# A change to a kernel

A Trainium2 kernel in raw Bass. Each change is traced through the code before it is run; then its result is given, and at the end why.

## The inputs

From the reference program:

~~~python
kernel_name = 'mk_gnn_resnorm_d4_gnn_r64_6934a2'
~~~

The reference program's inputs, by name, type and shape:

~~~text
x: float32 [100000, 64]
src: int32 [50000]
dst: int32 [50000]
edge_weight: float32 [50000]
edge_weight1: float32 [50000, 1]
L0_gnn_W0: float32 [6, 64, 128]
L0_gnn_b0: float32 [128]
L0_gnn_W1: float32 [6, 128, 64]
L0_gnn_b1: float32 [64]
L1_gnn_W_sl: float32 [64, 64]
L1_gnn_b_sl: float32 [64]
L1_gnn_W_sr: float32 [64, 64]
L1_gnn_Wg_l: float32 [64, 256]
L1_gnn_bg_l: float32 [256]
L1_gnn_Wg_r: float32 [64, 256]
L1_gnn_bg_r: float32 [256]
L1_gnn_att: float32 [4, 64]
L1_gnn_b_gat: float32 [64]
L1_gnn_gamma: float32 [64]
L1_gnn_beta: float32 [64]
L2_gnn_W: float32 [64, 64]
L2_gnn_root: float32 [64, 64]
L2_gnn_bias: float32 [64]
L3_gnn_W: float32 [64, 256]
L3_gnn_att_src: float32 [4, 64]
L3_gnn_att_dst: float32 [4, 64]
L3_gnn_bias: float32 [256]
L3_gnn_dense_w: float32 [256, 64]
L3_gnn_dense_b: float32 [64]
~~~

## The kernel

This version passes the check below. Parts that the changes do not touch are left out, as marked.

~~~python
import concourse.bass as bass
from concourse import mybir
from concourse.alu_op_type import AluOpType as ALU
from contextlib import ExitStack
F32 = mybir.dt.float32
I32 = mybir.dt.int32
ACT = mybir.ActivationFunctionType
AX = mybir.AxisListType
N = 100000
E = 50000
D = 64
HID = 128
HOPS = 5
HEADS = 4
P = 128
T = 391
C = T + 1
K8 = 8
NG = C // K8
RP = P * C
BLOCK = P * K8
DB = 98
CB = N
XW = D + 2
XL = D + HEADS
RING = 6
# ... lines 27 to 34 left out
class Sem:
    def __init__(self, handle, base):
        self.handle, self.base = handle, base
    def __call__(self, n):
        return self.handle, self.base + n
class Paced:
    def __init__(self, steps):
        self.steps = steps
        self.number = next(steps, None)
    def to(self, n):
        while self.number is not None and self.number < n:
            self.number = next(self.steps, None)
    def end(self):
        self.to(1 << 30)
class Staggered:
    def __init__(self, chains, apart):
        self.chains, self.apart = [Paced(c) for c in chains], apart
    def to(self, n):
        while True:
            at = [(c.number + i * self.apart, i) for i, c in enumerate(self.chains) if c.number is not None]
            if not at or min(at)[0] >= n:
                return
            c = self.chains[min(at)[1]]
            c.to(c.number + 1)
    def end(self):
        self.to(1 << 30)
# ... lines 61 to 66 left out
def over(a, n):
    return a.rearrange("p (k a) -> p k a", a=1).to_broadcast([P, a.shape[-1], n])
def bass_gnn_resnorm(nc, x, src, dst, edge_weight, edge_weight1, W0, b0, W1, b1, W_sl, b_sl, W_sr, Wg_l, bg_l,
# ... lines 70 to 73 left out
    def sem(name, total):
        if name not in handles:
            handles[name], counted[name] = nc.alloc_semaphore(name), 0
        s = Sem(handles[name], counted[name])
        counted[name] += total
        return s
    def dram(name, shape, dt=F32):
        return nc.dram_tensor(name, shape, dt, kind="Internal").ap()
    def sb(ctx, name, shape, dt=F32):
# ... lines 83 to 85 left out
    x66_rows = x66.rearrange("(n a) b -> n (a b)", a=XW // 2)
    xc = dram("xc", (RP, D))
    hop = [xc] + [dram(f"hop{k}", (RP, D)) for k in range(1, HOPS)]
    ytab = [dram(f"y{k}", (RP, D)) for k in range(HOPS + 1)]
    utab = [None] + [dram(f"u{k}", (RP, D)) for k in range(1, HOPS)] + [ytab[HOPS]]
# ... lines 91 to 94 left out
    PS = [stack.enter_context(nc.psum_tensor(f"bank{b}", [P, 512], F32)) for b in range(8)]
# ... lines 96 to 100 left out
    srci = sb(stack, "src_index", [P, C], I32)
    comb = sb(stack, "row_of_source", [P, C], I32)
    scat = sb(stack, "node_to_write", [P, C], I32)
    found = sb(stack, "place_of_source", [P, C], I32)
    go = sb(stack, "same_as_before", [P, C])
    nsame = sb(stack, "same_as_next", [P, C])
    first = sb(stack, "is_first_node", [P, C])
    final = sb(stack, "is_final_node", [P, C])
    norm = sb(stack, "norm_of_edge", [P, C])
    fnorm = sb(stack, "norm_of_first", [P, C])
# ... lines 111 to 129 left out
    def weights():
        chain, loaded, spread = sem("chain", 67), sem("weights_loaded", 0), sem("weights_spread", 0)
        with ExitStack() as ctx:
# ... lines 133 to 160 left out
            def load_weights(e):
                def put(o, i_):
                    made.append(1)
                    e.dma_start(o, i_).then_inc(loaded.handle, 16)
# ... lines 165 to 203 left out
            with nc.Block() as block:
                @block.sync
                def _(e):
# ... lines 207 to 225 left out
                def _(e):
# ... lines 227 to 232 left out
                def _(e):
# ... lines 234 to 265 left out
                def _(e):
# ... lines 267 to 275 left out
                    e.memset(wts["mean"][D:P, D:P], 1.0 / D).then_inc(chain.handle, 1)
                    e.wait_ge(*loaded(16 * LOADS))
# ... lines 278 to 327 left out
    class Work:
        def __init__(self, ctx, tag, steps, rounds, banks, names, outs, held=None, loads=1, wide=()):
            lanes = len(banks)
            self.steps, self.rounds, self.bank, self.held = steps, rounds, banks, held
            self.mine = [sum(l in self.lanes(r) for r in range(rounds)) for l in range(lanes)]
            self.chain = [sem(f"{tag}_chain{l}", steps * n) for l, n in enumerate(self.mine)]
            self.loaded = [sem(f"{tag}_loaded{l}", 16 * loads * n) for l, n in enumerate(self.mine)]
            self.stored = [[sem(f"{tag}_stored{b}{l}", 16 * k * n) for l, n in enumerate(self.mine)]
                           for b, k in enumerate(outs)]
            self.outs = outs
            self.buf = {n: [sb(ctx, f"{tag}_{n}{l}", [P, 512]) for l in range(lanes)] for n in names}
            self.out = [[sb(ctx, f"{tag}_out{b}{l}", [P, K8 * (XL if b in wide else D)]) for l in range(lanes)]
                        for b in range(len(outs))]
        def lanes(self, r):
            n = len(self.bank)
            return range(n) if self.held is None else range(min(n, self.held - n * r))
        def at(self, r, l, n):
            return self.chain[l](r * self.steps + n)
        def n(self, r, n):
            return r * self.steps + n
        def b(self, name, l):
            return self.buf[name][l][:, :]
    def turn_tensor(e, W, r, n, src_ap, loaded=False):
        yield W.n(r, n)
        for l in W.lanes(r):
            if loaded:
                e.wait_ge(*W.loaded[l](16 * (r + 1)))
# ... lines 355 to 360 left out
    def turn_scalar(e, W, r, n, into):
        yield W.n(r, n + 1)
        for l in W.lanes(r):
            e.wait_ge(*W.at(r, l, n + 1))
            e.copy(W.b(into, l), W.bank[l][0][:, :]).then_inc(W.chain[l].handle, 1)
    def unturn_vector(e, W, r, n, b, u=0):
        yield W.n(r, n + 1)
        for l in W.lanes(r):
            e.wait_ge(*W.at(r, l, n + 1))
            e.wait_ge(*W.stored[b][l](16 * (r * W.outs[b] + u)))
            e.tensor_copy(W.out[b][l][:, :], W.bank[l][0][:, :]).then_inc(W.chain[l].handle, 1)
    def unturn_sync(e, W, r, n, b, to):
        yield W.n(r, n + 2)
        for l in W.lanes(r):
            e.wait_ge(*W.at(r, l, n + 2))
            table, rows_ = to(l, r)
            e.dma_start(table, W.out[b][l][0:rows_, :]).then_inc(W.stored[b][l].handle, 16)
    def unturn_parts_tensor(e, W, r, n, name, w):
        yield W.n(r, n)
        for l in W.lanes(r):
            e.wait_ge(*W.at(r, l, n))
            for q in range(4):
                two = W.buf[name][l][:, q * P:(q + 1) * P]
# ... lines 384 to 386 left out
    def unturn_parts_vector(e, W, r, n, b, keep=None):
        yield W.n(r, n + 1)
        for l in W.lanes(r):
            e.wait_ge(*W.at(r, l, n + 1))
            e.wait_ge(*W.stored[b][l](16 * r * W.outs[b]))
            to = W.out[b][l][:].rearrange("p (k d) -> p k d", d=XL)
            parts = W.bank[l][1][:, 0:K8 * 2 * HEADS].rearrange("p (k h) -> p k h", k=K8)
# ... lines 394 to 396 left out
            e.tensor_copy(to[:, :, D:XL], parts[:, :, 0:HEADS]).then_inc(W.chain[l].handle, 1)
# ... lines 398 to 404 left out
    def act(e, W, r, n, o, i_, func, b=None, v=None, scale=1.0):
# ... lines 406 to 424 left out
    def norm_tensor(e, W, r, n, y, centred=False):
# ... lines 426 to 429 left out
    def norm_scalar(e, W, r, n, y, centred=False):
# ... lines 431 to 437 left out
    def norm_vector(e, W, r, n, o, y, centred=False, affine=False):
        n += 4 if centred else 5
        yield W.n(r, n)
        for l in W.lanes(r):
            e.wait_ge(*W.at(r, l, n))
            c = W.b(y, l) if centred else W.bank[l][1][:, :]
            e.tensor_tensor(W.b(o, l), c, W.b("tmp", l), ALU.mult).then_inc(W.chain[l].handle, 1)
# ... lines 445 to 467 left out
    def stores_end(e, W):
        for l in range(len(W.bank)):
            for b, n in enumerate(W.outs):
                e.wait_ge(*W.stored[b][l](16 * n * W.mine[l]))
# ... lines 472 to 474 left out
    def dense_load(e, W, r):
        for l in W.lanes(r):
            at, n = node_rows(2 * r + l)
            e.dma_start(W.buf["in"][l][0:n, :], x[at:at + n * K8, :].rearrange("(p k) d -> p (k d)", k=K8)
                        ).then_inc(W.loaded[l].handle, 16)
    def dense_sync(e, W, lo, hi):
        def into(tab):
# ... lines 482 to 507 left out
            yield from turn_tensor(e, W, r, U3, piece(W, "xT"))
# ... lines 509 to 513 left out
            yield from turn_tensor(e, W, r, U5, piece(W, "xT"))
# ... lines 515 to 527 left out
    def dense_vector(e, W, lo, hi):
        for r in range(lo, hi):
# ... lines 530 to 532 left out
            yield from tt(e, W, r, Y + 3, "a", "a", "xT", ALU.add)
# ... lines 534 to 536 left out
            yield from gat_vector(e, W, r, GM + 1, "xT", "yT")
            yield from unturn_vector(e, W, r, U3, 2)
            yield from tt(e, W, r, L2 + 2, "a", "a", "xT", ALU.add)
            yield from norm_vector(e, W, r, L2 + 3, "yT", "a")
            yield from unturn_parts_vector(e, W, r, U4, 3)
            yield from norm_vector(e, W, r, L3 + 2, "xT", "a", True)
            yield from unturn_vector(e, W, r, U5, 0, 1)
    ring, of_first, weighted, sums = [], [], [], []
    def stage_buffers(ctx):
        ring[:] = [sb(ctx, f"gathered{i}", [P, K8, XW]) for i in range(RING)]
        of_first[:] = [sb(ctx, f"of_first{i}", [P, K8, D]) for i in range(2)]
# ... lines 548 to 566 stand in the diff
        def gathered_of(self, g):
            return self.gathered[g % RING](16 * (K8 * (g // RING) + tiles(g)))
        def rows_of(self, g):
            lo = 2 if self.placed else 0
            return ring[g % RING][:, 0:tiles(g), lo:lo + D]
        def ended(self, g):
            return self.fixed(1) if g == NG - 1 else self.summed((g + 1) * K8)
    def gather(e, tab, index, into, top):
        return e.indirect_dma_start(out=into, out_offset=None, in_=tab,
                                    in_offset=bass.IndirectOffsetOnAxis(ap=index, axis=0), bounds_check=top,
                                    oob_is_err=False)
    def stage_gpsimd(e, st):
        for g in range(NG):
            if g >= RING and st.weight is None:
# ... lines 581 to 583 left out
            for k in range(tiles(g)):
                t = g * K8 + k
                into = ring[g % RING][:, k, 0:XW if st.placed else D]
                gather(e, st.table, st.index[:, t:t + 1], into, st.top).then_inc(st.gathered[g % RING].handle, 16)
    def stage_tensor(e, st, g, before):
        if g == 0 and before is not None:
            e.wait_ge(*before.fixed(1))
        n = tiles(g) * D
        e.wait_ge(*st.fed(g + 1))
        e.matmul(heads_bank[:, 0:n], ident[:], of_first[g % 2][:].rearrange("p k d -> p (k d)")[:, 0:n],
                 start=g == 0, stop=False).then_inc(st.headed.handle, 1)
    def carry_tensor(e, st, s):
        e.wait_ge(*st.summed(T))
        e.matmul(heads_bank[:, 0:D], link[:], s[:, K8 - 2, :], start=False, stop=True).then_inc(st.carried.handle, 1)
    def feed_vector(e, st, g, wd=None):
        n, c0 = tiles(g), g * K8
        cols = slice(c0, c0 + n)
# ... lines 601 to 615 stand in the diff
    def sum_vector(e, st, g, k, s, s_before):
        t = g * K8 + k
        m = st.rows_of(g) if st.weight is None else weighted[g % 2][:]
        if k == 0 and st.weight is not None:
            e.wait_ge(*st.weighed(g + 1))
        if t == 0:
            e.tensor_copy(s[:, 0, :], m[:, 0, :]).then_inc(st.summed.handle, 1)
            return
        e.wait_ge(*st.summed(t))
        b = s[:, k - 1, :] if k else s_before[:, K8 - 1, :]
        e.scalar_tensor_tensor(s[:, k, :], b, go[:, t:t + 1], m[:, k, :], ALU.mult, ALU.add).then_inc(st.summed.handle, 1)
    def fix_vector(e, st, s):
# ... lines 628 to 656 stand in the diff
                yield from unturn_parts_tensor(e, W, j, n, "aT", "lpair")
                yield from own_tensor(e, W, j, n + 2)
            else:
                yield from mm(e, W, j, 4, 1, [(wts["bd_l2root"][:], "xT"), (wts["bd_l2w"][:], "aT")])
                yield from norm_tensor(e, W, j, 7, "a")
                yield from unturn_parts_tensor(e, W, j, n, "aT", "g3pair")
    def mean_scalar(e, W, kind):
        for j in range(W.rounds):
            yield from turn_scalar(e, W, j, 0, "xT")
            yield from turn_scalar(e, W, j, 2, "aT")
            if kind == "h":
                yield from act(e, W, j, 5, "aT", None, ACT.Identity, b=1, v=wts["v_bsl"])
                yield from own_scalar(e, W, j, ROWS_OUT[kind] + 2)
            else:
                yield from act(e, W, j, 5, "a", None, ACT.Relu, b=1, v=wts["v_bl2"])
                yield from norm_scalar(e, W, j, 7, "a")
    def mean_vector(e, W, kind):
        for j in range(W.rounds):
            if kind == "x3":
                yield from tt(e, W, j, 6, "a", "a", "xT", ALU.add)
                yield from norm_vector(e, W, j, 7, "aT", "a")
            yield from unturn_parts_vector(e, W, j, ROWS_OUT[kind], 0, W.keep)
            if kind == "h":
                yield from own_vector(e, W, j, ROWS_OUT[kind] + 2)
    def own_tensor(e, W, r, n):
        for a in range(2):
            half, m = slice(a * D, (a + 1) * D), n + 6 * a
# ... lines 684 to 703 left out
    def own_scalar(e, W, r, n):
        for a in range(2):
# ... lines 706 to 713 left out
            for l in W.lanes(r):
                e.wait_ge(*W.at(r, l, m + 3))
                e.activation(W.buf["lin"][l][0:HEADS, :], W.bank[l][0][0:HEADS, :], ACT.Identity,
                             bias=wts["v_lin"][0:HEADS, 0:1]).then_inc(W.chain[l].handle, 1)
    def own_vector(e, W, r, n):
        for a in range(2):
            yield W.n(r, n + 6 * a + 5)
            for l in W.lanes(r):
                e.wait_ge(*W.at(r, l, n + 6 * a + 5))
                e.tensor_copy(W.keep_own(r, l)[:, a::2, :], W.bank[l][1][:, 0:4 * HEADS].rearrange("p (q h) -> p q h", h=HEADS)
                              ).then_inc(W.chain[l].handle, 1)
    def paced_sums(e, st, g, s, s_before, steps, lo, hi):
        for k in range(tiles(g)):
            sum_vector(e, st, g, k, s, s_before)
# ... lines 728 to 761 stand in the diff
        with ExitStack() as ctx:
            stage_buffers(ctx)
            wd = sb(ctx, "w_times_dis", [P, C])
            w = sb(ctx, "w", [P, C])
            own = sb(ctx, "own_place", [P, C, 2])
            xs = [sb(ctx, f"x_placed{i}", [P, K8, XW]) for i in range(3)]
            cat = [sb(ctx, f"cat{i}", [P, HOPS + 1, K8, D]) for i in range(2)]
            turned_t = [sb(ctx, f"conv_in{i}", [P, 512]) for i in range(3)]
            hid = [sb(ctx, f"hidden{i}", [P, 512]) for i in range(2)]
            ybuf = [sb(ctx, f"conv_out{i}", [P, HOPS + 1, K8, D]) for i in range(2)]
# ... lines 772 to 778 left out
            d, dnext, one, l_, dw, dc, rw, rc, rr, deg, cnt, _, r_, ipt, irest, sc = scratch[0:16]
# ... lines 780 to 783 left out
            mu = [sb(ctx, f"mean{i}", [P, K8]) for i in range(2)]
# ... lines 785 to 787 left out
            V = {n: i + 1 for i, n in enumerate(
                "cleared floats masks tests scans links turned ends carry filled sums counts over kept rooted roots "
                "rounded".split())}
            iv = sem("index_vector", len(V))
            it, ia, counted_ = sem("index_tensor", 3), sem("index_scalar", 1), sem("index_counted", 2)
            dst_in, rest_in = sem("dst_loaded", 16 * 3), sem("edges_loaded", 16 * 5)
            dense = Work(ctx, "dense", 64, DB // 2, [(PS[0], PS[1]), (PS[2], PS[3])],
                         ("in", "xT", "yT", "a", "b", "tmp"), (2, 1, 1, 1), wide=(1, 3))
            xc_put = [sem(f"xc_stored{i}", 16 * n) for i, n in enumerate(in_slots(RING, lambda g: 1))]
            xc_got = [sem(f"xc_gathered{i}", 16 * K8 * n) for i, n in enumerate(in_slots(RING, lambda g: 1))]
# ... lines 798 to 814 stand in the diff
            in_order = hops + [top] + ups
            EARLY = 30
            SLOTS = (2 + len(hops)) * NG
            LATE = (len(ups) - 1) * NG
            def early(slot):
                return -(-(slot + 1) * EARLY * 64 // SLOTS)
            def late(slot):
                return EARLY * 64 - (-(slot + 1) * (DB // 2 - EARLY) * 64 // LATE)
            def xc_gpsimd(e):
                e.wait_ge(*dst_in(48))
                for g in range(NG):
                    i = g % RING
                    e.wait_ge(*xc_put[i](16 * (g // RING)))
                    for k in range(K8):
                        t = g * K8 + k
                        gather(e, x, dsti[:, t:t + 1], ring[i][:, k, 0:D], N - 1).then_inc(xc_got[i].handle, 16)
            def place_gpsimd(e):
# ... lines 832 to 834 left out
                for t in range(T):
                    e.indirect_dma_start(out=x66, out_offset=bass.IndirectOffsetOnAxis(ap=place_at[:, t:t + 1], axis=0),
                                         in_=own[:, t, :], in_offset=None, bounds_check=N * XW // 2 - 1,
                                         oob_is_err=False).then_inc(placed.handle, 16)
            K6 = HOPS + 1
            Y_BANKS = (5, 6, 7)
            def conv_turn(e, g, m):
                n = K6 * g + m
                if m == 0:
                    e.wait_ge(*cat_in[g % 2](16 * HOPS * (g // 2 + 1)))
                    e.wait_ge(*top.ended(g))
                if n >= 2:
                    e.wait_ge(*conv["moved"](n - 1))
                two = cat[g % 2][:, m, :, :].rearrange("p k d -> p (k d)")
                for q in range(4):
                    t = e.transpose(PS[n % 2][:, q * P:(q + 1) * P], two[:, q * P:(q + 1) * P], ident[:])
                t.then_inc(conv["turned"].handle, 1)
            def conv_mult(e, g, m):
                n = K6 * g + m
                e.wait_ge(*conv["moved"](n + 1))
                if m == 0 and g:
                    e.wait_ge(*conv["biased"](2 * g))
                for a in range(2):
                    half = slice(a * D, (a + 1) * D)
                    t = e.matmul(PS[2 + a][:, :], wts["w0pair"][half, m, :], turned_t[n % 3][half, :], start=m == 0, stop=m == HOPS)
                t.then_inc(conv["mult"].handle, 1)
            def conv_moved_out(e, y):
                e.wait_ge(*conv["out_v" if y % 2 else "out_a"](y // 2 + 1))
            def conv_out(e, g):
                e.wait_ge(*conv["hidden"](2 * g + 2))
                for k in range(K8):
# ... lines 866 to 868 left out
                    e.matmul(PS[Y_BANKS[y % 3]][:, 0:K6 * D], hid[k % 2][:, (k // 2) * P:(k // 2 + 1) * P],
                             wts["w1cat"][:].rearrange("p k m -> p (k m)"), start=True,
                             stop=True).then_inc(conv["product"].handle, 1)
# ... lines 872 to 880 left out
            def conv_move(e, g, m):
                n = K6 * g + m
                e.wait_ge(*conv["turned"](n + 1))
                if n >= 3:
                    e.wait_ge(*conv["mult"](n - 2))
                e.copy(turned_t[n % 3][:, :], PS[n % 2][:, :]).then_inc(conv["moved"].handle, 1)
# ... lines 887 to 889 left out
            def conv_out_scalar(e, g):
                e.wait_ge(*y_put[g % 2](16 * K6 * (g // 2)))
                for k in range(0, K8, 2):
                    into, of = y_columns(g, k)
                    e.wait_ge(*conv["product"](K8 * g + k + 1))
                    e.copy(into, of).then_inc(conv["out_a"].handle, 1)
            def conv_out_vector(e, g):
                e.wait_ge(*y_put[g % 2](16 * K6 * (g // 2)))
                for k in range(1, K8, 2):
                    into, of = y_columns(g, k)
                    e.wait_ge(*conv["product"](K8 * g + k + 1))
                    e.tensor_copy(into, of).then_inc(conv["out_v"].handle, 1)
            def conv_scalar(e, g):
# ... lines 903 to 908 left out
                e.wait_ge(*conv["mult"](K6 * (g + 1)))
                e.wait_ge(*conv["product"](K8 * g))
                for a in range(2):
                    e.activation(hid[a][:, :], PS[2 + a][:, :], ACT.Identity,
                                 bias=wts["v_b0"][:, 0:1]).then_inc(conv["biased"].handle, 1)
            def conv_leak(e, g):
                for a in range(2):
                    e.wait_ge(*conv["biased"](2 * g + a + 1))
                    e.scalar_tensor_tensor(hid[a][:, :], hid[a][:, :], 0.01, hid[a][:, :], ALU.mult,
                                           ALU.max).then_inc(conv["hidden"].handle, 1)
# ... lines 919 to 921 left out
            def x1_scale(e, g):
                e.wait_ge(*rooted(g + 1))
                e.wait_ge(*ups[-1].stored[g % 3](16 * (g // 3)))
                e.tensor_tensor(o_buf[g % 3], v_buf[g % 2], over(rs[g % 2][:], D), ALU.mult).then_inc(ups[-1].added.handle, 1)
            def x1_rows(e, g):
                v, m, n = v_buf[g % 2], mu[g % 2], 7 * g
                e.wait_ge(*ups[-1].ended(g))
                e.wait_ge(*y_got[-1][g % 3](16 * (g // 3 + 1)))
                e.wait_ge(*xc_in_got[g % 3](16 * (g // 3 + 1)))
                if g >= 2:
                    e.wait_ge(*ups[-1].added(g - 1))
                e.tensor_tensor(v, sums[g % 3][:], y_in[g % 3], ALU.add).then_inc(x1v.handle, 1)
# ... lines 934 to 947 left out
                e.tensor_tensor(v, v, over(m[:], D), ALU.add).then_inc(x1v.handle, 1)
            with nc.Block() as block:
                @block.gpsimd
                def _(e):
# ... lines 952 to 956 left out
                    e.wait_ge(*placed(16 * T))
                    for i in range(RING):
                        e.wait_ge(*xc_put[i](16 * in_slots(RING, lambda g: 1)[i]))
                    for st, before in zip(in_order, [None] + in_order):
                        if st is ups[0]:
                            for i in range(2):
                                e.wait_ge(*y_put[i](16 * (HOPS + 1) * in_slots(2, lambda g: 1)[i]))
                        elif before is not None:
                            for i in range(3):
                                e.wait_ge(*before.stored[i](16 * in_slots(3, lambda g: 1)[i]))
                        stage_gpsimd(e, st)
                @block.sync
                def _(e):
# ... lines 970 to 975 left out
                    e.dma_start(srci[0:FULL, 0:T], whole(src)).then_inc(rest_in.handle, 16)
                    e.dma_start(srci[FULL:P, 0:REST], rest(src)).then_inc(rest_in.handle, 16)
# ... lines 978 to 995 left out
                    for g in range(NG):
# ... lines 997 to 1002 left out
                        e.dma_start(columns(xc, g), ring[i][:, :, 0:D]).then_inc(xc_put[i].handle, 16)
# ... lines 1004 to 1006 left out
                    for n, st in enumerate(hops):
                        for g in range(NG):
                            e.wait_ge(*st.ended(g))
                            e.dma_start(columns(hop[n + 1], g), sums[g % 3][:]).then_inc(st.stored[g % 3].handle, 16)
                            steps.to(early((2 + n) * NG + g))
                    steps.end()
                    def cat_load(g):
                        if g >= 2:
                            e.wait_ge(*conv["turned"](6 * (g - 1)))
                        for m in range(HOPS):
                            e.dma_start(cat[g % 2][:, m, :, :], columns(hop[m], g)).then_inc(cat_in[g % 2].handle, 16)
                    def y_store(g):
                        e.wait_ge(*conv["out_a"](4 * (g + 1)))
                        e.wait_ge(*conv["out_v"](4 * (g + 1)))
                        for k in range(HOPS + 1):
                            e.dma_start(columns(ytab[k], g), ybuf[g % 2][:, k, :, :]).then_inc(y_put[g % 2].handle, 16)
                    for i in range(3):
                        e.wait_ge(*hops[-1].stored[i](16 * in_slots(3, lambda g: 1)[i]))
# ... lines 1025 to 1031 left out
                    for i in range(2):
                        e.wait_ge(*y_put[i](16 * (HOPS + 1) * in_slots(2, lambda g: 1)[i]))
                    steps = Paced(dense_sync(e, dense, EARLY, DB // 2))
                    for n, st in enumerate(ups):
                        def y_load(g):
                            if g >= 3 and st.k:
                                e.wait_ge(*st.added(g - 2))
                            elif g >= 3:
                                e.wait_ge(*x1v(7 * (g - 3) + 4))
                            elif n:
                                e.wait_ge(*ups[n - 1].added(NG))
                            e.dma_start(y_in[g % 3], columns(ytab[st.k], g)).then_inc(y_got[n][g % 3].handle, 16)
                            if st.k == 0:
                                e.dma_start(xc_in[g % 3], columns(xc, g)).then_inc(xc_in_got[g % 3].handle, 16)
                        y_load(0)
                        y_load(1)
                        for g in range(NG):
                            if g + 2 < NG:
                                y_load(g + 2)
                            if st.k:
                                e.wait_ge(*st.added(g + 1))
                                e.dma_start(columns(utab[st.k], g), o_buf[g % 3]).then_inc(st.stored[g % 3].handle, 16)
                                steps.to(late(n * NG + g))
                            elif g:
                                e.wait_ge(*st.added(g))
                                e.dma_start(columns(x1, g - 1, CB), o_buf[(g - 1) % 3]).then_inc(st.stored[(g - 1) % 3].handle, 16)
                        if st.k == 0:
                            e.wait_ge(*st.added(NG))
                            e.dma_start(columns(x1, NG - 1, CB), o_buf[(NG - 1) % 3]).then_inc(st.stored[(NG - 1) % 3].handle, 16)
# ... lines 1061 to 1063 left out
                    for i in range(3):
                        e.wait_ge(*ups[-1].stored[i](16 * in_slots(3, lambda g: 1)[i]))
                @block.tensor
                def _(e):
# ... lines 1068 to 1074 left out
                    steps = Paced(dense_tensor(e, dense, 0, EARLY))
# ... lines 1076 to 1095 left out
                    e.wait_ge(*conv["out_a"](4 * NG))
                    e.wait_ge(*conv["out_v"](4 * NG))
                    steps = Paced(dense_tensor(e, dense, EARLY, DB // 2))
# ... lines 1099 to 1108 left out
                def _(e):
# ... lines 1110 to 1127 left out
                def _(e):
# ... lines 1129 to 1159 left out
                    e.tensor_tensor(sc[:, n], first[:, n], irest[:, n], ALU.mult).then_inc(iv.handle, 1)
# ... lines 1161 to 1167 left out
                    e.tensor_tensor(lf[:, n], l_[:, n], first[:, n], ALU.mult).then_inc(iv.handle, 1)
# ... lines 1169 to 1191 left out
                    e.scalar_tensor_tensor(cnt[:, n], first[:, n], cf[:, 1:2], cnt[:, n], ALU.mult, ALU.add).then_inc(iv.handle, 1)
# ... lines 1193 to 1199 left out
                    e.wait_ge(*iv(V["sums"]))
# ... lines 1201 to 1211 left out
                    e.wait_ge(*iv(V["over"]))
# ... lines 1213 to 1230 left out
                    for n, st in enumerate(hops):
                        for g in range(NG):
                            slot = (2 + n) * NG + g
                            feed_vector(e, st, g, wd)
                            e.wait_ge(*st.stored[g % 3](16 * (g // 3)))
                            paced_sums(e, st, g, sums[g % 3], sums[(g - 1) % 3], steps, early(slot - 1), early(slot))
                        if n == 0:
                            e.tensor_copy(d[:, 0:T], found[:, 0:T])
                            e.tensor_copy(dw[:, 0:T], srci[:, 0:T]).then_inc(combined.handle, 1)
                            e.wait_ge(*combined(1))
                            e.tensor_scalar(dc[:, 0:T], d[:, 0:T], float(ABSENT), None, ALU.is_lt)
                            e.scalar_tensor_tensor(rw[:, 0:T], d[:, 0:T], float(CB), dw[:, 0:T], ALU.add,
# ... lines 1243 to 1246 left out
                            e.tensor_tensor(comb[:, 0:T], rw[:, 0:T], dw[:, 0:T], ALU.add).then_inc(combined.handle, 1)
                    steps.end()
                    none = Paced(iter(()))
                    for g in range(NG):
                        feed_vector(e, top, g)
                        if g >= 2:
                            e.wait_ge(*conv["turned"](6 * (g - 1)))
                        paced_sums(e, top, g, cat[g % 2][:, HOPS, :, :], cat[(g - 1) % 2][:, HOPS, :, :], none, 0, 0)
                        if g >= 2:
                            conv_out_vector(e, g - 2)
                        if g:
                            conv_leak(e, g - 1)
# ... lines 1259 to 1264 stand in the diff
                            slot = n * NG + g
                            if st.k == 0 and g:
                                x1_spread(e, g - 1)
                            feed_vector(e, st, g)
                            if g >= 3 and st.k:
                                e.wait_ge(*st.added(g - 2))
                            elif g >= 3:
                                e.wait_ge(*x1v(7 * (g - 3) + 1))
                            if st.k:
                                paced_sums(e, st, g, sums[g % 3], sums[(g - 1) % 3], steps, late(slot - 1), late(slot))
                                e.wait_ge(*st.ended(g))
                                e.wait_ge(*y_got[n][g % 3](16 * (g // 3 + 1)))
                                e.wait_ge(*st.stored[g % 3](16 * (g // 3)))
                                e.tensor_tensor(o_buf[g % 3], sums[g % 3][:], y_in[g % 3], ALU.add).then_inc(st.added.handle, 1)
                                continue
                            paced_sums(e, st, g, sums[g % 3], sums[(g - 1) % 3], none, 0, 0)
                            if g:
                                x1_scale(e, g - 1)
                            x1_rows(e, g)
                        if st.k == 1:
                            steps.end()
                    x1_spread(e, NG - 1)
                    x1_scale(e, NG - 1)
# ... lines 1288 to 1319 stand in the diff
        e.wait_ge(*fv(FILL["packed"]))
        e.matmul(bank[:, 0:H2], link_end[:], own[:, :, T], start=True, stop=True).then_inc(ft.handle, 1)
    def fill_vector(e, fv, ft, parts, own_part, own, fill, last, bank, lg):
        p = lambda a, b: parts[:, :, a:b].rearrange("p c h -> p h c")
        n = slice(0, T)
        e.tensor_copy(own[:, 0:HEADS, :], p(HEADS, H2))
        e.tensor_tensor(own[:, HEADS:, :], p(0, HEADS), p(HEADS, H2), ALU.add).then_inc(fv.handle, 1)
        e.wait_ge(*fv(FILL["own"]))
        if own_part is None:
            e.scalar_tensor_tensor(own[:, HEADS:, :], own[:, HEADS:, :], 0.2, own[:, HEADS:, :], ALU.mult,
                                   ALU.max).then_inc(fv.handle, 1)
        else:
            e.tensor_tensor(own[:, HEADS:, :], own[:, HEADS:, :], own_part[:].rearrange("p c h -> p h c"),
# ... lines 1333 to 1349 left out
    def logits2(parts, own_part, lg):
# ... lines 1351 to 1359 left out
        with ExitStack() as ctx:
# ... lines 1361 to 1373 left out
            def at(l, r, n):
                return chain[l](8 * r + n)
            def got_all(i):
                return got[i % RING](16 * sum(tiles(g) for g in ORDER[i % RING:i + 1:RING]))
            def of(i, l):
                return pair[i % RING][:, 4 * l:4 * l + 4, :]
# ... lines 1380 to 1433 left out
            def spread_vector(e, i):
# ... lines 1435 to 1439 left out
                e.tensor_tensor(s[:, 0:n, :], node[i % 2][:, 0:n, :], over(mlast[:, c0:c0 + n], D), ALU.mult).then_inc(masked.handle, 1)
# ... lines 1441 to 1455 left out
            with nc.Block() as block:
                @block.sync
                def _(e):
                    def load(i):
                        if i >= 2:
                            e.wait_ge(*masked(i - 1))
                        e.dma_start(node[i % 2][:], columns(hh, ORDER[i], CB)[:, :, 0:D]).then_inc(node_in[i % 2].handle, 16)
                    e.dma_start(fixrow[:], columns(hh, NG - 1, CB)[:, K8 - 1, 0:D]).then_inc(fixed_in.handle, 16)
# ... lines 1464 to 1475 left out
                def _(e):
                    e.wait_ge(*last_moved(1))
                    for i in range(NG):
# ... lines 1479 to 1484 left out
                        for k in range(tiles(g)):
                            t = g * K8 + k
                            gather(e, hh, comb[:, t:t + 1], pair[i % RING][:, k, D:PW], CB + RP - 1).then_inc(got[i % RING].handle, 16)
                @block.tensor
                def _(e):
# ... lines 1490 to 1494 left out
                def _(e):
                    Staggered([quads_scalar(e, l) for l in range(2)], 4).end()
                @block.vector
                def _(e):
# ... lines 1499 to 1514 left out
    def logits3(parts, lg):
# ... lines 1516 to 1519 left out
        with ExitStack() as ctx:
            rows_ = [sb(ctx, f"source_row{i}", [P, K8, XL]) for i in range(RING)]
# ... lines 1522 to 1527 left out
            with nc.Block() as block:
                @block.sync
                def _(e):
# ... lines 1531 to 1537 left out
                def _(e):
                    for g in range(NG):
# ... lines 1540 to 1542 left out
                        for k in range(tiles(g)):
                            t = g * K8 + k
                            gather(e, x3, comb[:, t:t + 1], rows_[g % RING][:, k, :], CB + RP - 1).then_inc(got[g % RING].handle, 16)
                @block.tensor
                def _(e):
                    fill_tensor(e, fv, ft, own, PS[0])
                @block.vector
                def _(e):
# ... lines 1551 to 1561 left out
    def softmax_terms(lg, tiny):
# ... lines 1563 to 1566 left out
        with ExitStack() as ctx:
# ... lines 1568 to 1578 left out
            with nc.Block() as block:
                @block.tensor
                def _(e):
# ... lines 1582 to 1589 left out
                def _(e):
# ... lines 1591 to 1593 left out
                def _(e):
# ... lines 1595 to 1623 left out
                        m = e.scalar_tensor_tensor(mf[:, h, n], fence["first"][:, n], c[:, 0, h:h + 1], mf[:, h, n], ALU.add, ALU.max)
# ... lines 1625 to 1663 left out
    def attend(tab, v2, lg):
# ... lines 1665 to 1678 left out
        with ExitStack() as ctx:
# ... lines 1680 to 1693 left out
            def at(g, n):
                return lanes[g % LANES].at(g // LANES, 0, n)
            def turned_in(g):
                return at(g, 12)
            def rows_tensor(e, l):
                W = lanes[l]
                for j in range(W.rounds):
                    g = LANES * j + l
                    yield from turn_tensor(e, W, j, 0, piece(W, "raw1"), True)
                    yield W.n(j, 2)
                    e.wait_ge(*ended(g + 1))
                    for i in range(4):
                        q, c = i // 2, i % 2
                        def part(l_, n):
# ... lines 1708 to 1720 left out
                    yield from turn_tensor(e, W, j, LAST, piece(W, "aT"))
            def rows_scalar(e, l):
                W = lanes[l]
                for j in range(W.rounds):
# ... lines 1725 to 1734 left out
                    if v2:
                        e.wait_ge(*W.stored[0][0](16 * j))
# ... lines 1737 to 1750 left out
            with nc.Block() as block:
                @block.sync
                def _(e):
                    def load(g):
# ... lines 1755 to 1757 left out
                        e.dma_start(hs[l][:, 0:tiles(g), :], columns(hs_t, g)[:, 0:tiles(g), :]).then_inc(got[l].handle, 16)
                        if v2:
                            if g >= LANES:
                                e.wait_ge(*owned(g - LANES + 1))
                            e.dma_start(mine[l], columns(tab, g, CB)[:, :, 0:D]).then_inc(mine_in[l].handle, 16)
                    def load_raw(g):
# ... lines 1764 to 1767 left out
                        e.dma_start(raw[l], columns(x1 if v2 else tab, g, CB)[:, :, 0:D]).then_inc(lanes[l].loaded[0].handle, 16)
                    def store(g):
                        W = lanes[g % LANES]
                        e.wait_ge(*at(g, STEPS))
                        e.dma_start(columns(x2, g, CB), W.out[0][0][:].rearrange("p (k d) -> p k d", k=K8)
                                    ).then_inc(W.stored[0][0].handle, 16)
# ... lines 1774 to 1777 left out
                    for g in range(NG):
                        n = tiles(g)
                        e.wait_ge(*summed(g * K8 + n - 1))
                        e.dma_start(columns(srows, g), S[g % LANES][:]).then_inc(kept[g % LANES].handle, 16)
# ... lines 1782 to 1793 left out
                def _(e):
                    def first_heads():
# ... lines 1796 to 1798 left out
                        gather(e, srows, headrow[:, 0:1], head[:, :], RP - 1).then_inc(found_head.handle, 16)
# ... lines 1800 to 1816 left out
                def _(e):
                    steps = steps_of(rows_vector, e)
                    e.memset(head[:], 0.0).then_inc(cleared.handle, 1)
                    for g in range(NG):
# ... lines 1821 to 1844 left out
                        e.wait_ge(*(mine_in[l](16 * (g // LANES + 1)) if v2 else lanes[l].loaded[0](16 * (g // LANES + 1))))
# ... lines 1846 to 1860 left out
                def _(e):
                    steps_of(rows_scalar, e).end()
                @block.tensor
                def _(e):
# ... lines 1865 to 1869 left out
    def layer(kind, tab, into):
        v2 = kind == "h"
        with ExitStack() as ctx:
            lg = sb(ctx, "logits", [P, H2, C])
            with ExitStack() as inner:
                parts = sb(inner, "parts_of_row", [P, C, H2])
                if v2:
                    own_part = sb(inner, "own_part_of_row", [P, C, HEADS])
# ... lines 1878 to 1894 left out
def kernel(**inputs):
# ... lines 1896 to 1901 left out
    for name in _INS:
        a = _np.ascontiguousarray(inputs[name])
        arrays[f"in_{name}_dram"] = a
        args.append(nc.dram_tensor(f"in_{name}_dram", a.shape, _mybir.dt.from_np(a.dtype), kind="ExternalInput").ap())
    args.append(nc.dram_tensor("out_0_dram", (N, D), _mybir.dt.float32, kind="ExternalOutput").ap())
# ... lines 1907 to 1909 left out
~~~

## The check

Each version is built for the chip and then run in the instruction-level simulator with its race detector on. The run must end, and the outputs must be finite and agree with the reference within bounds. A version can fail by a data race, a semaphore race, a deadlock, NaN or inf, wrong values, a read of memory that it has not written, or a refusal by the build. The simulator fills memory that was never written with NaN and refuses most reads of bytes that still belong to an earlier tile. The race detector takes semaphore waits and drains, with what follows from them, as order. Queue order serves between TensorE's matmuls and transposes, except in the row-tile case below; on another engine it does not order a compute instruction's write after an earlier compute instruction's read, whatever the distance. It also counts as data races, when nothing orders them, two engines on one PSUM bank and 32-partition quadrant, reads included; two matmuls from different row tiles of one tiling mode into one bank and quadrant; and two Pool instructions in which different Q7 cores both read or both write the same 16 partitions, the cores being counted from each operand's start partition. A wait on an engine's compute instruction covers its earlier compute instructions. Most reads of SBUF or PSUM bytes last written under another tensor's name are refused, padding included.

## Change 1, to the kernel above

~~~diff
--- before.py
+++ after.py
@@ -548,19 +548,22 @@
         weighted[:] = [sb(ctx, f"weighted{i}", [P, K8, D]) for i in range(2)]
         sums[:] = [sb(ctx, f"sums{i}", [P, K8, D]) for i in range(3)]
     heads_bank = PS[4]
+    norm_b, fnorm_b, first_b = PS[5][:, 0:C], PS[6][:, 0:C], PS[7][:, 0:C]
     def columns(tab, g, base=0):
         return tab[base:base + RP, :].rearrange("(p c) d -> p c d", c=C)[:, g * K8:(g + 1) * K8, :]
     def in_slots(n, per):
         return [sum(per(g) for g in range(i, NG, n)) for i in range(n)]
     class Stage:
-        def __init__(self, table, top, index, weight, kind, k=0):
+        def __init__(self, table, top, index, weight, of_first, kind, k=0):
             self.table, self.top, self.index, self.weight, self.kind, self.k = table, top, index, weight, kind, k
+            self.of_first = of_first
             self.placed = kind == "placed"
             self.gathered = [sem(f"gathered{i}", 16 * n) for i, n in enumerate(in_slots(RING, tiles))]
             self.fed, self.headed = sem("first_fed", NG), sem("first_added", NG)
             self.weighed, self.summed = sem("weighed", NG if weight is not None else 0), sem("summed", T)
             self.carried, self.fixed = sem("carried", 1), sem("fixed", 1)
             self.normed = sem("normed", 2 * NG if self.placed else 0)
+            self.in_bank = sem("weights_in_bank", 1 if kind == "mean" else 0)
             self.added = sem("added", NG if kind in ("up", "mean") else 0)
             if kind in ("placed", "hop", "up"):
                 self.stored = [sem(f"rows_stored{i}", 16 * n) for i, n in enumerate(in_slots(3, lambda g: 1))]
@@ -601,15 +604,16 @@
         e.wait_ge(*st.gathered_of(g))
         rows_ = st.rows_of(g)
         if st.placed:
-            e.tensor_tensor(norm[:, cols], wd[:, cols], ring[g % RING][:, 0:n, 1], ALU.mult).then_inc(st.normed.handle, 1)
+            e.tensor_tensor(norm_b[:, cols], wd[:, cols], ring[g % RING][:, 0:n, 1], ALU.mult).then_inc(st.normed.handle, 1)
             e.tensor_copy(found[:, cols], ring[g % RING][:, 0:n, 0].bitcast(I32))
             e.wait_ge(*st.normed(2 * g + 1))
-            e.tensor_tensor(fnorm[:, cols], norm[:, cols], first[:, cols], ALU.mult).then_inc(st.normed.handle, 1)
+            e.tensor_tensor(fnorm_b[:, cols], norm_b[:, cols], first[:, cols], ALU.mult).then_inc(st.normed.handle, 1)
+            e.tensor_copy(norm[:, cols], norm_b[:, cols])
             e.wait_ge(*st.normed(2 * g + 2))
+            e.tensor_copy(fnorm[:, cols], fnorm_b[:, cols])
         if g >= 2:
             e.wait_ge(*st.headed(g - 1))
-        f = first if st.weight is None else fnorm
-        e.tensor_tensor(of_first[g % 2][:, 0:n, :], rows_, over(f[:, cols], D), ALU.mult).then_inc(st.fed.handle, 1)
+        e.tensor_tensor(of_first[g % 2][:, 0:n, :], rows_, over(st.of_first[:, cols], D), ALU.mult).then_inc(st.fed.handle, 1)
         if st.weight is not None:
             e.tensor_tensor(weighted[g % 2][:, 0:n, :], rows_, over(st.weight[:, cols], D),
                             ALU.mult).then_inc(st.weighed.handle, 1)
@@ -628,29 +632,28 @@
         e.wait_ge(*st.carried(1))
         e.tensor_reduce(s[:, K8 - 1, :], heads_bank[:, :].rearrange("p (k d) -> p d k", d=D), AX.X,
                         ALU.add).then_inc(st.fixed.handle, 1)
+    MEAN_LANES = 3
     MEAN_STEPS = {"h": 20, "x3": 15}
     ROWS_OUT = {"h": 6, "x3": 13}
-    def mean_load(e, W, tab, g):
-        j, l = g // 2, g % 2
-        if j:
-            e.wait_ge(*W.at(j - 1, l, 1))
-        e.dma_start(W.buf["raw1"][l][:].rearrange("p (k d) -> p k d", k=K8), columns(tab, g, CB)
-                    ).then_inc(W.loaded[l].handle, 16)
+    def mean_load(e, lanes, tab, g):
+        r, W = g // MEAN_LANES, lanes[g % MEAN_LANES]
+        if r:
+            e.wait_ge(*W.at(r - 1, 0, 1))
+        e.dma_start(W.buf["raw1"][0][:].rearrange("p (k d) -> p k d", k=K8), columns(tab, g, CB)
+                    ).then_inc(W.loaded[0].handle, 16)
     def mean_sync(e, W, kind, tab):
         n = ROWS_OUT[kind] + 2
-        for j in range(W.rounds):
-            yield W.n(j, n)
-            for l in W.lanes(j):
-                e.wait_ge(*W.at(j, l, n))
-                e.dma_start(columns(tab, 2 * j + l, CB), W.out[0][l][:].rearrange("p (k d) -> p k d", k=K8)
-                            ).then_inc(W.stored[0][l].handle, 16)
+        for r in range(W.rounds):
+            yield W.n(r, n)
+            e.wait_ge(*W.at(r, 0, n))
+            e.dma_start(columns(tab, MEAN_LANES * r + W.place, CB), W.out[0][0][:].rearrange("p (k d) -> p k d", k=K8)
+                        ).then_inc(W.stored[0][0].handle, 16)
     def mean_tensor(e, W, st, kind):
         n = ROWS_OUT[kind]
         for j in range(W.rounds):
             yield from turn_tensor(e, W, j, 0, piece(W, "raw1"), True)
             yield W.n(j, 2)
-            for l in W.lanes(j):
-                e.wait_ge(*st.added(2 * j + l + 1))
+            e.wait_ge(*st.added(MEAN_LANES * j + W.place + 1))
             yield from turn_tensor(e, W, j, 2, piece(W, "raw2"))
             if kind == "h":
                 yield from mm(e, W, j, 4, 1, [(wts["bd_sr"][:], "xT"), (wts["bd_sl"][:], "aT")])
@@ -728,34 +731,41 @@
             steps.to(lo + (hi - lo) * (k + 1) // K8)
         if g == NG - 1:
             fix_vector(e, st, s)
-    def means_sync(e, W, kind, tab, into):
-        steps, half = Paced(mean_sync(e, W, kind, into)), W.steps / 2
+    def mean_steps(of, lanes):
+        return Staggered([of(W) for W in lanes], lanes[0].steps / MEAN_LANES)
+    def mean_due(W, slot, part):
+        return (slot + part - 1.2) * W.steps / MEAN_LANES
+    def means_sync(e, lanes, kind, tab, into):
+        steps = mean_steps(lambda W: mean_sync(e, W, kind, into), lanes)
         for g in range(NG):
-            mean_load(e, W, tab, g)
-            steps.to(int((g - 1) * half))
+            mean_load(e, lanes, tab, g)
+            steps.to(mean_due(lanes[0], g - 1, 0))
         steps.end()
-        stores_end(e, W)
-    def means_tensor(e, st, W, kind):
-        steps, half = Paced(mean_tensor(e, W, st, kind)), W.steps / 2
+        for W in lanes:
+            stores_end(e, W)
+    def means_tensor(e, st, lanes, kind):
+        steps = mean_steps(lambda W: mean_tensor(e, W, st, kind), lanes)
         for g in range(NG):
             if g:
                 stage_tensor(e, st, g - 1, None)
-            steps.to(int((g - 1) * half))
+            steps.to(mean_due(lanes[0], g, 0))
         stage_tensor(e, st, NG - 1, None)
         carry_tensor(e, st, sums[(NG - 1) % 3])
         steps.end()
-    def means_vector(e, st, W, kind):
-        steps, half = Paced(mean_vector(e, W, kind)), W.steps / 2
+    def means_vector(e, st, lanes, kind):
+        steps = mean_steps(lambda W: mean_vector(e, W, kind), lanes)
+        e.tensor_copy(first_b, first[:]).then_inc(st.in_bank.handle, 1)
+        e.wait_ge(*st.in_bank(1))
         for g in range(NG):
-            j, l = g // 2, g % 2
+            r, W = g // MEAN_LANES, lanes[g % MEAN_LANES]
             feed_vector(e, st, g)
             if g >= 3:
                 e.wait_ge(*st.added(g - 2))
-            paced_sums(e, st, g, sums[g % 3], sums[(g - 1) % 3], steps, int((g - 2) * half), int((g - 1) * half))
+            paced_sums(e, st, g, sums[g % 3], sums[(g - 1) % 3], steps, mean_due(W, g, 0), mean_due(W, g, g < NG - 1))
             e.wait_ge(*st.ended(g))
-            if j:
-                e.wait_ge(*W.at(j - 1, l, 3))
-            e.tensor_tensor(W.buf["raw2"][l][:].rearrange("p (k d) -> p k d", k=K8), sums[g % 3][:],
+            if r:
+                e.wait_ge(*W.at(r - 1, 0, 3))
+            e.tensor_tensor(W.buf["raw2"][0][:].rearrange("p (k d) -> p k d", k=K8), sums[g % 3][:],
                             over(rcnt[:, g * K8:(g + 1) * K8], D), ALU.mult).then_inc(st.added.handle, 1)
         steps.end()
     def main():
@@ -798,17 +808,18 @@
             xs_in = [sem(f"x_in{i}", 16 * len(range(i, DB, 3))) for i in range(3)]
             xs_out = [sem(f"x_out{i}", 16 * len(range(i, DB, 3))) for i in range(3)]
             placed, combined, lned = sem("placed", 16 * T), sem("combined", 4), sem("logarithm", NG)
+            weights_back = sem("weights_in_bank", 1)
             place_at = sb(ctx, "place_to_write", [P, C], I32)
             diag = sb(ctx, "first_dst", [P, P])
-            hops = [Stage(x66_rows, N - 1, srci, norm, "placed")]
+            hops = [Stage(x66_rows, N - 1, srci, norm_b, fnorm_b, "placed")]
             for k in range(2, HOPS):
-                hops.append(Stage(hop[k - 1], RP - 1, found, norm, "hop"))
-            top = Stage(hop[HOPS - 1], RP - 1, found, norm, "top")
+                hops.append(Stage(hop[k - 1], RP - 1, found, norm_b, fnorm_b, "hop"))
+            top = Stage(hop[HOPS - 1], RP - 1, found, norm, fnorm, "top")
             conv = {n: sem("conv_" + n, per * NG) for n, per in
                     (("turned", 6), ("moved", 6), ("mult", 6), ("biased", 2), ("hidden", 2), ("product", 8), ("out_a", 4), ("out_v", 4))}
             cat_in = [sem(f"cat_loaded{i}", 16 * HOPS * n) for i, n in enumerate(in_slots(2, lambda g: 1))]
             y_put = [sem(f"y_stored{i}", 16 * (HOPS + 1) * n) for i, n in enumerate(in_slots(2, lambda g: 1))]
-            ups = [Stage(utab[k + 1], RP - 1, found, norm, "up", k) for k in range(HOPS - 1, -1, -1)]
+            ups = [Stage(utab[k + 1], RP - 1, found, norm_b, fnorm_b, "up", k) for k in range(HOPS - 1, -1, -1)]
             y_got = [[sem(f"y_loaded{i}", 16 * n) for i, n in enumerate(in_slots(3, lambda g: 1))] for _ in ups]
             xc_in_got = [sem(f"xc_loaded{i}", 16 * n) for i, n in enumerate(in_slots(3, lambda g: 1))]
             x1v, squared, spread_, rooted = sem("x1_vector", 7 * NG), sem("squared", NG), sem("variance", NG), sem("rooted", NG)
@@ -1259,6 +1270,11 @@
                     conv_out_vector(e, NG - 2)
                     conv_leak(e, NG - 1)
                     conv_out_vector(e, NG - 1)
+                    e.wait_ge(*conv["out_a"](4 * NG))
+                    e.wait_ge(*conv["out_v"](4 * NG))
+                    e.tensor_copy(norm_b, norm[:])
+                    e.tensor_copy(fnorm_b, fnorm[:]).then_inc(weights_back.handle, 1)
+                    e.wait_ge(*weights_back(1))
                     steps = Paced(dense_vector(e, dense, EARLY, DB // 2))
                     for n, st in enumerate(ups):
                         for g in range(NG):
@@ -1288,32 +1304,35 @@
     def mean_stage(kind, tab, into, parts, own_part=None):
         with ExitStack() as ctx:
             stage_buffers(ctx)
-            st = Stage(tab, CB + RP - 1, comb, None, "mean")
-            W = Work(ctx, "rows", MEAN_STEPS[kind], (NG + 1) // 2, [(PS[0], PS[1]), (PS[2], PS[3])],
-                     ("raw1", "raw2", "xT", "aT") + (("z0", "z1", "lin") if kind == "h" else ("a", "tmp")), (1,), NG, wide=(0,))
-            def keep(r, l):
-                at = (2 * r + l) * K8
-                return parts[:, at:at + K8, :]
-            def keep_own(r, l):
-                at = (2 * r + l) * K8
-                return own_part[:, at:at + K8, :]
-            W.keep, W.keep_own = keep, keep_own
+            st = Stage(tab, CB + RP - 1, comb, None, first_b, "mean")
+            names = ("raw1", "raw2", "xT", "aT") + (("z0", "z1", "lin") if kind == "h" else ("a", "tmp"))
+            lanes = [Work(ctx, f"rows{l}", MEAN_STEPS[kind], len(range(l, NG, MEAN_LANES)), [two], names, (1,), wide=(0,))
+                     for l, two in enumerate(((PS[0], PS[1]), (PS[2], PS[3]), (PS[5], PS[6])))]
+            for l, W in enumerate(lanes):
+                W.place = l
+                def keep(r, _, l=l):
+                    at = (MEAN_LANES * r + l) * K8
+                    return parts[:, at:at + K8, :]
+                def keep_own(r, _, l=l):
+                    at = (MEAN_LANES * r + l) * K8
+                    return own_part[:, at:at + K8, :]
+                W.keep, W.keep_own = keep, keep_own
             with nc.Block() as block:
                 @block.gpsimd
                 def _(e):
                     stage_gpsimd(e, st)
                 @block.sync
                 def _(e):
-                    means_sync(e, W, kind, tab, into)
+                    means_sync(e, lanes, kind, tab, into)
                 @block.tensor
                 def _(e):
-                    means_tensor(e, st, W, kind)
+                    means_tensor(e, st, lanes, kind)
                 @block.scalar
                 def _(e):
-                    Paced(mean_scalar(e, W, kind)).end()
+                    mean_steps(lambda W: mean_scalar(e, W, kind), lanes).end()
                 @block.vector
                 def _(e):
-                    means_vector(e, st, W, kind)
+                    means_vector(e, st, lanes, kind)
     H2 = 2 * HEADS
     FILL = {n: i + 1 for i, n in enumerate("own packed inside ended carried filled taken".split())}
     def fill_tensor(e, fv, ft, own, bank):
~~~

### Trace

1. The diff in order.
   - `norm_b`, `fnorm_b` and `first_b` become views of banks 5, 6 and 7, each 392 fp32 columns.
   - `Stage` gains an `of_first` argument and the `weights_in_bank` semaphore.
   - `feed_vector` writes the two weights to PSUM and copies them to SBUF.
   - The mean helpers go from one two-lane `Work` to three one-lane `Work`s, with fractional pacing in `mean_due`.
   - `means_vector` first copies `first[:]` into bank 7.
   - In `main`, hops and ups read the banks, `top` reads SBUF, and a copy back to the banks precedes the ups.
   - `mean_stage` gives lanes banks (0,1), (2,3), (5,6).

2. Size and legality. 392 × 4 = 1568 bytes fits a 2 KiB bank. The product into `norm_b` has two SBUF inputs. The product into `fnorm_b` reads `norm_b` from PSUM and `first` from SBUF. `weighed` and `fed` each read one PSUM view and one SBUF ring. The Trainium skill's PSUM page allows VectorE one tensor input from PSUM and fp32 writes to it; all of these comply. No Pool or DMA operand names a bank view.

3. Order inside `feed_vector`, placed stage, g=0. `norm_b` is written and `normed` becomes 1. The wait on 1 precedes the readers of `norm_b`. `fnorm_b` gives 2, and the wait on 2 precedes both the SBUF copy and `of_first`. For g=48 the values are 97 and 98, within 2·49. Is the SBUF copy without an increment safe for `top`? Later waits on `summed` of the same engine cover it long before `top` begins.

4. Does bank 5 or 6 meet TensorE early? In the hops the dense work holds banks 0 to 3 and heads bank 4. `conv_out` writes banks 5, 6, 7 only after `hidden(2g+2)`, incremented by `conv_leak` on the vector queue after every hop. That wait covers the hops' reads of the bank views. `top` reads `norm` and `fnorm` in SBUF, so it does not clash. The index phase's banks are in left-out lines.

5. The copy back. Before it stand `out_a(4 * NG)` and `out_v(4 * NG)`, which are 196 each. Each product of conv has one reader, scalar for even k and vector for odd k. All products are read, so neither TensorE nor ScalarE still touches banks 5 to 7. `weights_back(1)` then precedes the first feed of the ups; the `norm_b` copy, issued earlier on the engine, is covered by the same wait.

6. Semaphore bases. `weights_in_bank` is taken in `main` with total 1 and base 0. Non-mean stages add 0. The first mean gets base 1 and waits 2; the next gets base 2 and waits 3. Each adds exactly one increment. The lane names `rows0`, `rows1`, `rows2` have their own handles; the two kinds reuse them with counted bases.

7. Lane counts: `len(range(l, 49, 3))` is 17, 16, 16. Group 48 is lane 0, round 16. `keep` binds `l=l`, and its start is (3·16+0)·8 = 384, ending at 392, inside `parts`. `stores_end` uses `W.mine[0]`, equal to the rounds.

8. Banks in the mean stage: lanes use 0, 1, 2, 3, 5, 6; heads 4; `first_b` 7. Only VectorE touches bank 7. Each lane has its own chain, which orders its pair of banks.

9. Can the pacing deadlock? Let a be steps/3: 6.67 for "h", 5 for "x3". Group G's step n sits at G·a+n on every engine, so chunks are ordered by one common time and a chunk waits only on earlier ones. Tensor at loop g runs `stage_tensor(g-1)`, then chunks below (g−1.2)a. Its `added` wait for group G is at G·a+2, so G ≤ g−2 for both kinds; the vector produces that without needing later heads.

10. Vector at g runs chunks below (g−0.2)a. The tensor reaches them at loop g+1, after `stage_tensor(g)`, which needs `fed(g+1)`; the vector has already issued `feed_vector(g)`. At loop g+1 the tensor may wait `added(g)`, already given by the previous vector trip. The floor division leaves the vector at lo+6 instead of lo+6.67 for "h"; the remainder runs in the next trip after its feed, which needs from the tensor engine only `headed(g)`, from `stage_tensor(g-1)`, finished in tensor loop g. No cycle.

11. Last trip, g=48: `g < NG - 1` is False, so lo = hi = 46.8a. The vector finishes those chunks, sums seven tiles and waits `carried(1)`. Tensor loop 48 has the same limit 46.8a, in which group 47's wait at 47a+2 is not included. It then issues the last head and the carry. No cycle here either.

12. Reuse of `raw2`: group g waits for step 3 of group g−3. The tensor turn sits at (g−3)a+2, below (g−2.2)a, so loop g−1 has done it; its release is by chain value 3. `raw1` is released by value 1 at distance three. Sync's stores at 8 ("h") or 15 ("x3") run under (g−2.2)a and concern groups whose loads are issued. No chain waits on an unissued load.

13. Space: the h stage gains one lane of seven 2 KiB buffers and a 2176-byte output, about 16 KiB. The printed mean-stage buffers are well below those of `main`; the full total cannot be formed. Nine row semaphores replace six, plus one.

14. Who writes each byte of the whole-width copies? `norm[:]`, `fnorm[:]` and `first[:]` span 392 columns. `feed_vector` writes `norm` and `fnorm` only in columns 0 to 390, since group 48 has seven tiles. Column 391 needs a writer elsewhere, such as the initial "cleared" work. That part of the vector body is left out, as is most of the code for `first`. No printed line settles this. The column is not consumed from the banks, because every feed uses `tiles(g)` columns, so values cannot go wrong; only an initialisation refusal remains possible.

15. Weighing. The order, banks, counts and pacing all close. The riskiest new access is the refill of banks 5 and 6 after conv, closed by the two waits on 196 and by `weights_back(1)`. The open risk is column 391 of `norm[:]` and `fnorm[:]`, whose clearing is not printed and would otherwise be a never-written read. A verdict cannot rest on that unseen line, so the forecast is a pass with that reservation.

Verdict before the run: it passes the check (chance of passing: 63 in 100).

### Result

The version read memory that it had not written, or went out of bounds.

~~~text
RuntimeError: Attempt to read data for sbuf tensor norm_of_edge_1 (id: 19) accessed memory that's partially uninitialized
~~~

## Trying a fix

Step 14 left open the column that fails. `norm_of_edge_1` is `norm`: its column 391 evidently has no writer, and `norm[:]` reads it in the refill. A repair can copy only columns 0 to `T`; `fnorm[:]` and `first[:]` likely share the slip.

~~~diff
--- before.py
+++ after.py
@@ -755,5 +755,5 @@
     def means_vector(e, st, lanes, kind):
         steps = mean_steps(lambda W: mean_vector(e, W, kind), lanes)
-        e.tensor_copy(first_b, first[:]).then_inc(st.in_bank.handle, 1)
+        e.tensor_copy(first_b[:, 0:T], first[:, 0:T]).then_inc(st.in_bank.handle, 1)
         e.wait_ge(*st.in_bank(1))
         for g in range(NG):
@@ -1273,6 +1273,6 @@
                     e.wait_ge(*conv["out_a"](4 * NG))
                     e.wait_ge(*conv["out_v"](4 * NG))
-                    e.tensor_copy(norm_b, norm[:])
-                    e.tensor_copy(fnorm_b, fnorm[:]).then_inc(weights_back.handle, 1)
+                    e.tensor_copy(norm_b[:, 0:T], norm[:, 0:T])
+                    e.tensor_copy(fnorm_b[:, 0:T], fnorm[:, 0:T]).then_inc(weights_back.handle, 1)
                     e.wait_ge(*weights_back(1))
                     steps = Paced(dense_vector(e, dense, EARLY, DB // 2))
~~~

The three copies now read and write 391 columns, which are the columns that `feed_vector` writes and later reads through `cols`. No semaphore, count or buffer changes. The remaining risk lies behind the old stop: the ups on the refilled banks and the three-lane mean stages may not have run yet, so a race or a deadlock there could still show. The order found in the trace makes a pass more likely than not. Chance of passing: 75 in 100.

The patched version passed the check.

The pass confirms that the unwritten column read by the refill was the fault, and cures it: the refill stops at `T` and gives up nothing of the change. The `first[:]` hunk was a guess at left-out lines. The forecast's "the columns that `feed_vector` writes" is false for `first`, which `feed_vector` only reads. The patched version was not run on a chip.

## Why change 1 failed

The check refuses most reads that include bytes never written, this copy's among them, whether or not the value is used later. Before the change the printed reads of `norm` and `fnorm` took only `cols`, the same columns that `feed_vector` wrote, so the pad column was never touched.

On a chip the whole-width copy would only move a stale value into the last bank column, and by the printed code no feed uses it.

The trace in hindsight. Step 14 found the exact place, then supposed a writer "such as the initial "cleared" work", and step 15 set the unseen line aside and forecast a pass with a reservation. The name `cleared` in `V` does not say that `norm` is cleared.

The printed code leaned the other way. Every printed write of `norm` and `fnorm` uses `cols`, the stages need no column beyond those, and neighbouring copies are cut to `0:T`, as in `e.tensor_copy(d[:, 0:T], found[:, 0:T])`. A pad column with no need and no printed writer should have outweighed a guessed writer.

Step 14 also grouped `first[:]` with the other two. Its writers are left out and its copy stands in the mean stage, so the failing run says nothing of it. Steps 5, 10 and 11, on the refill's waits and the pacing, agree with the pass.

To carry over. When a change reads more of a buffer than the earlier reads did, add up the columns its writers cover: the check refuses most reads of a column without a writer, even if nothing consumes the value. Where lines are left out, take a pad column with no need and no printed writer as probably unwritten.
